# A change to a kernel

A Trainium2 kernel in raw Bass. Each change is traced through the code before it is run; then its result is given, and at the end why.

## The inputs

From the reference program:

~~~python
kernel_name = 'mk_decoder_preln_d4_seqx_r8_30cd80'
~~~

The reference program's inputs, by name, type and shape:

~~~text
x: float32 [8, 128, 256]
ctx_2048: float32 [8, 128, 256]
mask_BxS2_if1: int32 [8, 128]
mask_BxS2_bk0: bool [8, 128]
L0_attn_Wu: float32 [256, 256]
L0_attn_bu: float32 [256]
L0_attn_Wv: float32 [256, 256]
L0_attn_bv: float32 [256]
L0_attn_Wg1: float32 [64, 256]
L0_attn_bg1: float32 [64]
L0_attn_Wg2: float32 [256, 64]
L0_attn_bg2: float32 [256]
L0_attn_conv_w: float32 [256, 1, 3]
L0_attn_conv_b: float32 [256]
L0_xattn_w: float32 [256]
L0_xattn_u: float32 [256]
L0_ffn_router_w: float32 [32, 256]
L0_ffn_gate_w: float32 [32, 96, 256]
L0_ffn_up_w: float32 [32, 96, 256]
L0_ffn_down_w: float32 [32, 256, 96]
L1_attn_Wq: float32 [256, 256]
L1_attn_Wk: float32 [256, 64]
L1_attn_Wv: float32 [256, 64]
L1_attn_Wo: float32 [256, 256]
L1_xattn_wq: float32 [256, 2048]
L1_xattn_wk: float32 [256, 512]
L1_xattn_wv: float32 [256, 512]
L1_xattn_wo: float32 [2048, 256]
L1_xattn_wk_ctx: float32 [256, 512]
L1_xattn_wv_ctx: float32 [256, 512]
L1_xattn_q_norm_w: float32 [128]
L1_xattn_k_norm_w: float32 [128]
L1_ffn_gate_w: float32 [256, 8]
L1_ffn_gate_b: float32 [8]
L1_ffn_expert_w: float32 [8, 256, 256]
L1_ffn_expert_b: float32 [8, 256]
L2_attn_W_in: float32 [256, 1288]
L2_attn_conv_w: float32 [768, 4]
L2_attn_conv_b: float32 [768]
L2_attn_dt_bias: float32 [8]
L2_attn_A_log: float32 [8]
L2_attn_D_param: float32 [8]
L2_attn_norm_w: float32 [512]
L2_attn_W_out: float32 [512, 256]
L2_xattn_w_q: float32 [256, 256]
L2_xattn_w_k: float32 [64, 256]
L2_xattn_w_v: float32 [64, 256]
L2_xattn_w_o: float32 [256, 256]
L2_xattn_b_o: float32 [256]
L2_ffn_w_gate: float32 [1024, 256]
L2_ffn_w_up: float32 [1024, 256]
L2_ffn_w_down: float32 [256, 1024]
L3_attn_in_proj_w: float32 [2112, 256]
L3_attn_conv1d_weight: float32 [1536, 1, 4]
L3_attn_conv1d_bias: float32 [1536]
L3_attn_z_bias: float32 [512]
L3_attn_D: float32 [64]
L3_attn_out_proj_w: float32 [256, 512]
L3_ffn_Wr: float32 [16, 256]
L3_ffn_br: float32 [16]
L3_ffn_W1: float32 [1024, 256]
L3_ffn_W2: float32 [256, 1024]
~~~

## The kernel

This version passes the check below. Parts that the changes do not touch are left out, as marked.

~~~python
from contextlib import ExitStack
import numpy as np
import concourse.bass as bass
from concourse import mybir
P = 128
NB = 8
D = 256
N = NB * P
G = 512
BANKS = 8
NEG = -1e30
LOW, IMM = -3.0e38, -3.3e38
# ... lines 13 to 15 left out
F32 = mybir.dt.float32
BF16 = mybir.dt.bfloat16
CST = dict(ident=128, tri=128, strict=128, ones=128, causal=128, cos1=128, sin1=128,
           cosx=128, sinx=128, nf=512, first=128, blk=4)
VEC = dict(bu=2, bv=2, bg1=1, bg2=2, cw0=6, cb0=2, w=2, u=2, rw0=64, qn=1, kn=1, qns=1, kns=1,
           cw2=24, cb2=6, nw2=4, cw3=48, cb3=12, gate_b=8, dt_bias=8, A_log=8, D2=8, D3=64,
           br=16, z_bias=4, b_o=256, eps5=1, eps6=1, one=1, zero=1)
W_L0A = dict(WuT=512, WvT=512, g1T=128, g2T=256)
W_QUAD = dict(gate_up=4 * 384, down=3 * 256)
W_L1A = dict(q=512, qs=512, k=512, ks=512, v=128, o=512)
W_L1X = dict(q=4096, k=1024, v=1024, kc=1024, vc=1024, o=4096)
W_L1F = dict(gate=16, e=4096)
W_L2A = dict(inp=2 * 1288, out=1024)
W_L2X = dict(q=512, k=512, v=128, o=512)
W_L2F = dict(gate=2048, up=2048, down=2048)
W_L3A = dict(inp=2 * 2112, out=1024)
W_L3F = dict(r=32, w1=2048, w2=2048)
NE = 32
EI = 96
KV, XH = 4, 16
UNITS = NB * 8
ROUNDS = -(-UNITS // 3)
EXP_COLS = 640
QUADS = NE // 4
QUAD_COLS = sum(W_QUAD.values())
# ... lines 41 to 47 stand in the diff
ARENA_B = 12288
V_WINDOWS = sum(W_L1A.values())
def offsets(sizes):
    at, out = 0, {}
    for name, n in sizes.items():
        out[name] = (at, at + n)
        at += n
    return out, at
def plans():
    ln = [("ln", g, c) for g in range(2) for c in range(2)]
    out = [("o", bp) for bp in range(4)]
    p = {}
    guv = [[(k, rc, g) for g in range(2) for k in ("gate", "u", "v")] for rc in range(2)]
    p["l0a"] = ln + [("h", g) for g in range(2)] + guv[0] + [("ctx", g, c) for g in range(2) for c in range(2)] + guv[1] + out
    l = list(ln)
    for b in range(NB + 2):
        if b < NB:
            l += [("kc", b), ("vc", b)]
        if b >= 2:
            l += [("kt", b - 2)]
    p["l0x"] = l + out
    l = list(ln) + [("r",), ("rt",)] + [("acc", bp) for bp in range(4)]
    for m in range(CHUNKS):
        l += [(k, m, g) for g in range(2) for k in ("gate", "up")]
        l += [("wt",)] if m == 0 else []
# ... lines 73 to 192 left out
def build(nc, a, out):
    plan = plans()
    job_of, bank_of, use_of = banks(plan)
    with ExitStack() as ctx:
# ... lines 197 to 204 left out
        XN = sb("XN", NB * D)
# ... lines 206 to 232 left out
        down_done, side_by_side = sem("down_done"), sem("side_by_side")
        y_out = sem("y_out")
        ctx_w_in, kc_in, vc_in = sem("ctx_w_in"), [sem(f"kc_in{i}") for i in range(2)], [sem(f"vc_in{g}") for g in range(2)]
        parked = [sem(f"parked{i}") for i in range(3)]
        k_park = nc.dram_tensor("k_park", (NB, P, G), F32, kind="Internal").ap()
        v_park = nc.dram_tensor("v_park", (NB, P, G), F32, kind="Internal").ap()
        x_final = sem("x_final")
        class Handoff:
            def __init__(self, name):
                self.sem, self.given, self.taken = sem(name), 0, 0
            def give(self):
                self.given += 1
                return 1
            def next(self):
                self.taken += 1
                return self.taken
        act_to_pe, dve_to_pe = Handoff("act_to_pe"), Handoff("dve_to_pe")
        act_to_dve, dve_to_act = Handoff("act_to_dve"), Handoff("dve_to_act")
        dve_to_pool, pool_to_dve, pool_own = Handoff("dve_to_pool"), Handoff("pool_to_dve"), sem("pool_own")
        tables_ready, queries_out = sem("tables_ready"), Handoff("queries_out")
        halves_ready, steps_ready, rates_ready = sem("halves_ready"), sem("steps_ready"), sem("rates_ready")
        half_steps, turned, head_squares, head_roots = Handoff("half_steps"), Handoff("turned"), Handoff("head_squares"), Handoff("head_roots")
        to_turn, key_normed, key_rooted = Handoff("to_turn"), Handoff("key_normed"), Handoff("key_rooted")
        key_squares, key_roots, scaled_keys, to_park = Handoff("key_squares"), Handoff("key_roots"), Handoff("scaled_keys"), Handoff("to_park")
        weight_sums, weight_scales, weights_ready = sem("weight_sums"), sem("weight_scales"), sem("weights_ready")
# ... lines 258 to 264 stand in the diff
        def stepper(name):
            own, latest = Handoff(name), []
            def step(to=own):
                if isinstance(to, int):
                    latest[:] = [bank_free[bank_of[to]], use_of[to] + 1]
                else:
                    to.give()
                    latest[:] = [to.sem, to.given]
                return latest[0], 1
            return step, lambda: tuple(latest)
        dve_step, dve_last = stepper("dve_own")
        act_step, act_last = stepper("act_own")
        def bank(j, rows=P, cols=G):
            return PS[0:rows, bank_of[j] * G:bank_of[j] * G + cols]
        def full(j):
            return bank_full[bank_of[j]], use_of[j] + 1
        def freed(j):
            return bank_free[bank_of[j]], use_of[j] + 1
        block = ctx.enter_context(nc.Block())
        MAGIC = float(3 << 22)
        def r3(ap, b):
            return ap.rearrange("p (a b) -> p a b", b=b)
        def xt(c, lo, hi, T=None):
            return (T or XT)[:, c * N + lo:c * N + hi]
        sm = lambda lo, n: small[:, lo:lo + n]
# ... lines 290 to 294 left out
        def wk(lo, n, p0=0, p1=P):
            return work[p0:p1, lo:lo + n]
        def wkb(lo, n, p0=0, p1=P):
            return work[p0:p1, lo:lo + n // 2].bitcast(BF16)
# ... lines 299 to 303 left out
        parts, parts_t, pick = wkb(16384, NB * 96), wkb(16896, N, 0, 96), wkb(17408, 1024, 0, 96)
# ... lines 305 to 348 left out
        def l3a_step(n):
            return XN[:, (n % 4) * G:(n % 4 + 1) * G] if n % 4 < 2 else wk(15360 + (n % 4 - 2) * G, G)
# ... lines 351 to 354 left out
        def l2f_normed(g):
            return C[:, 0:1024] if g == 0 else XN[:, 1024:2048]
        def l2f_whole(g):
            return C[:, 1024:1536].bitcast(BF16) if g == 0 else wkb(8704, 1024)
        def l2f_xt(g):
            return C[:, 1536:2048].bitcast(BF16) if g == 0 else wkb(9216, 1024)
# ... lines 361 to 364 left out
        from_half = XN[:, 1024:2048]
        def l1x_p(u):
            return wk(16384, 1024) if u % 2 == 0 else XN[:, 0:1024]
        def l1x_pt(u):
            return wk(17408, 1024) if u % 2 == 0 else XN[:, 1024:2048]
# ... lines 370 to 446 left out
        def _(pool):
            both = WA[:, V_WINDOWS:V_WINDOWS + 2072 + 56]
            pool_steps = [1]
            nc.gpsimd.memset(sm(112, 4), -0.5).then_inc(pool_own, 1)
            pool.wait_ge(pool_own, 1)
            nc.gpsimd.memset(head_power, -0.5).then_inc(pool_own, 1)
            pool.wait_ge(pool_own, 2)
            pool_steps[0] += 1
            def roots():
                for g in range(2):
                    pool.wait_ge(dve_to_pool.sem, dve_to_pool.next())
                    var = r3(sm(64 + 8 * g, 8), 2)[:, :, 1]
                    nc.gpsimd.tensor_scalar(sm(116 + 4 * g, 4), var, 1e-5, None, ALU.add).then_inc(pool_own, 1)
                    pool_steps[0] += 1
                    pool.wait_ge(pool_own, pool_steps[0])
                    nc.gpsimd.tensor_tensor(sm(88 + 4 * g, 4), sm(116 + 4 * g, 4), sm(112, 4), ALU.pow).then_inc(pool_to_dve.sem, pool_to_dve.give())
# ... lines 463 to 481 left out
            for b in range(NB):
                pool.wait_ge(key_squares.sem, key_squares.next())
                nc.gpsimd.tensor_scalar(sm(320 + 4 * b, 4), sm(288 + 4 * b, 4), 1.0 / P, 1e-6, ALU.mult, ALU.add).then_inc(pool_own, 1)
                pool_steps[0] += 1
                pool.wait_ge(pool_own, pool_steps[0])
                nc.gpsimd.tensor_tensor(sm(352 + 4 * b, 4), sm(320 + 4 * b, 4), sm(112, 4), ALU.pow).then_inc(key_roots.sem, key_roots.give())
# ... lines 488 to 501 left out
            def turn(q, cos, sin):
# ... lines 503 to 505 left out
                nc.gpsimd.tensor_tensor(h(t, 0), h(q, 64), bc(sin, 64, 64), ALU.mult).then_inc(pool_own, 1)
                nc.gpsimd.tensor_tensor(h(t, 64), h(q, 0), bc(sin, 0, 64), ALU.mult).then_inc(pool_own, 1)
                pool_steps[0] += 2
                pool.wait_ge(pool_own, pool_steps[0])
                nc.gpsimd.tensor_tensor(q, q, bc(cos, 0, P), ALU.mult).then_inc(pool_own, 1)
                pool_steps[0] += 1
                pool.wait_ge(pool_own, pool_steps[0])
                nc.gpsimd.tensor_tensor(q, q, t, ALU.add).then_inc(pool_own, 1)
                pool_steps[0] += 1
                pool.wait_ge(pool_own, pool_steps[0])
            pool.wait_ge(wb_in, 16)
            pool.wait_ge(key_rooted.sem, key_rooted.next())
            for w in range(8):
# ... lines 519 to 527 left out
                if w == 0:
                    pool.sem_inc(turned.sem, turned.give())
                else:
                    nc.gpsimd.tensor_tensor(kk, kk, r3(l1x_root, P), ALU.mult).then_inc(turned.sem, turned.give())
                lo = w % 4 * 16
                pool.wait_ge(head_squares.sem, head_squares.next())
                nc.gpsimd.tensor_scalar(sm(768 + lo, 16), sm(768 + lo, 16), P * 1e-6, None, ALU.add).then_inc(pool_own, 1)
                pool_steps[0] += 1
                pool.wait_ge(pool_own, pool_steps[0])
                nc.gpsimd.tensor_tensor(sm(640 + lo, 16), sm(768 + lo, 16), head_power, ALU.pow).then_inc(head_roots.sem, head_roots.give())
# ... lines 538 to 546 left out
            for b in range(NB):
                pool.wait_ge(gate_squares.sem, gate_squares.next())
                nc.gpsimd.tensor_scalar(sm(144 + b, 1), sm(144 + b, 1), 1.0 / 512, 1e-5, ALU.mult, ALU.add).then_inc(pool_own, 1)
                pool_steps[0] += 1
                pool.wait_ge(pool_own, pool_steps[0])
                nc.gpsimd.tensor_tensor(sm(152 + b, 1), sm(144 + b, 1), sm(112, 1), ALU.pow).then_inc(gate_roots.sem, gate_roots.give())
# ... lines 553 to 555 left out
            for i, n in enumerate(("gate", "up", "down")):
                w = W(WB, W_L2F, n)
                for step in range(3):
                    if done:
                        pool.wait_ge(weights_ready, done)
                    if step == 0:
                        ins = nc.gpsimd.tensor_scalar(w, w, sm(139 + i, 1), MAGIC, ALU.mult, ALU.add)
                    elif step == 1:
                        ins = nc.gpsimd.tensor_scalar(w, w, MAGIC - 1.0, MAGIC + 1.0, ALU.max, ALU.min)
                    else:
                        ins = nc.gpsimd.tensor_scalar(wq[:, i * 2048:(i + 1) * 2048], w, MAGIC, None, ALU.subtract)
                    ins.then_inc(weights_ready, 1)
                    done += 1
            def next_step(ins):
                ins.then_inc(pool_own, 1)
                pool_steps[0] += 1
                pool.wait_ge(pool_own, pool_steps[0])
            for g in range(2):
                pool.wait_ge(dve_to_pool.sem, dve_to_pool.next())
                var, rstd, t = r3(sm(64 + 8 * g, 8), 2)[:, :, 1], sm(88 + 4 * g, 4), sm(116 + 4 * g, 4)
                next_step(nc.gpsimd.tensor_scalar(t, var, 1e-5, None, ALU.add))
                nc.gpsimd.tensor_tensor(rstd, t, sm(112, 4), ALU.pow).then_inc(pool_to_dve.sem, pool_to_dve.give())
                pool.wait_ge(pool_to_dve.sem, pool_to_dve.given)
                next_step(nc.gpsimd.tensor_tensor(t, var, rstd, ALU.mult))
                next_step(nc.gpsimd.tensor_tensor(t, t, rstd, ALU.mult))
                next_step(nc.gpsimd.tensor_scalar(t, t, 1e-6, None, ALU.add))
                nc.gpsimd.tensor_tensor(sm(152 + 4 * g, 4), t, sm(112, 4), ALU.pow).then_inc(rms_to_dve.sem, rms_to_dve.give())
            def hidden_rms(g):
                t = sm(116 + 4 * g, 4)
                pool.wait_ge(squares_to_pool.sem, 4 * g + 4)
                next_step(nc.gpsimd.tensor_scalar(t, sm(144 + 4 * g, 4), 1.0 / 1024, 1e-6, ALU.mult, ALU.add))
# ... lines 587 to 618 stand in the diff
                scale(b)
            roots()
            pool.wait_ge(halves_ready, 2)
            pool.wait_ge(steps_ready, 1)
            pool.wait_ge(*full(job_of["l3a", "ln", 1, 1]))
            for half in range(2):
                lo, other = 64 * half, 64 - 64 * half
                nc.gpsimd.tensor_copy(dt_exchanged[lo:lo + 64, :], wk(14336, 512, other, other + 64)).then_inc(halves_ready, 1)
                pool.wait_ge(halves_ready, 3 + half)
            for i in range(4):
                nc.gpsimd.memset(l3a_x(i), 0.0).then_inc(windows_zero, 1)
            for g in range(2):
                if g:
                    pool.wait_ge(*full(job_of["l3a", "yb", 0, 7]))
                for i in range(4):
                    lo = 14336 + (4 * g + i) * 64
                    nc.gpsimd.tensor_copy(r3(wk(10240 + i * G, G), 8), wk(lo, 64).unsqueeze(2).to_broadcast([P, 64, 8])).then_inc(rates_ready, 1)
                for u in range(32):
                    n = 32 * g + u
                    if n >= 4:
                        pool.wait_ge(*full(job_of["l3a", "seg", (n - 4) // 32, (n - 4) % 32]))
                    steps = dt_exchanged[:, n * 8:n * 8 + 8] if n % 2 else wk(14336 + n * 8, 8)
                    nc.gpsimd.tensor_tensor(r3(l3a_step(n), 64), steps.unsqueeze(2).to_broadcast([P, 8, 64]),
                                            tri_halves.unsqueeze(1).to_broadcast([P, 8, 64]), ALU.mult).then_inc(half_steps.sem, half_steps.give())
# ... lines 643 to 645 left out
        def _(pe):
# ... lines 647 to 668 left out
            def ln(layer, halves=(0, 1)):
                transposes(layer, "ln", XN, True, halves)
# ... lines 671 to 691 left out
            def quantised_transposes(layer, g):
                pe.wait_ge(whole_input.sem, whole_input.next())
                o = begin(layer, "qt", g).bitcast(BF16)
                for c in range(2):
                    for i in range(4):
                        ins = nc.tensor.transpose(o[:, c * G + i * P:c * G + (i + 1) * P], l2f_whole(g)[:, i * D + c * P:i * D + (c + 1) * P], identb[:, :])
                end(ins)
            def heads(layer, wo, pad):
                kbd = r3(wk(0, 8 * N), N)
                for key in heads_plan(SUMS_AT if layer == "l2x" else None):
# ... lines 702 to 709 left out
                    if key[0] == "s":
# ... lines 711 to 723 left out
                        for u, o in zip(units, os):
                            r, b, c = 32 * (u % 4), u // 8, u // 4 % 2
                            end(mm(r3(o, P), XN[r:r + 32, c * N + b * P:c * N + (b + 1) * P],
# ... lines 727 to 1019 left out
            for b in range(NB + 4):
                if b < NB:
                    pe.wait_ge(decay_steps.sem, decay_steps.next())
                    for hh in range(2):
                        o = begin("l2a", "seg", b, hh)
                        end(mm(o, cst("strict"), XN[:, (b % 2) * 1024 + hh * G:(b % 2) * 1024 + (hh + 1) * G], True, True))
# ... lines 1026 to 1056 left out
                        o = begin("l2x", n, c, g)
                        end(from_xt(o, P, g, lambda cc: w2(n, cc * D + c * P, cc * D + c * P + P), T))
            values("l2x", w2("v"), CT)
            pe.wait_ge(act_to_pe.sem, act_to_pe.next())
            pe.wait_ge(act_to_pe.sem, act_to_pe.next())
            for g in range(2):
                o = begin("l2x", "mask", g)
                for i in range(4):
                    ins = mm(o[:, i * P:(i + 1) * P], onesb[:, :], pad1[:, (4 * g + i) * P:(4 * g + i + 1) * P], True, True)
                end(ins)
            for g in range(2):
                pe.wait_ge(*freed(J("l2x", "mask", g)))
            heads("l2x", w2("o"), masks)
            pe.wait_ge(weights_ready, 9)
            for what, b in quantised_order():
                if what == "qt":
                    quantised_transposes("l2f", 1)
                if what == "in":
                    g, t = b // 4, b % 4 * P
                    for h in range(2):
                        for i, n in enumerate(("gate", "up")):
                            o = begin("l2f", n, b, h)
                            for c in range(2):
                                pe.wait_ge(*freed(J("l2f" if g else "l2x", "qt", g)))
                                ins = mm(o, l2f_xt(g)[:, c * G + t:c * G + t + P],
# ... lines 1082 to 1088 stand in the diff
                        ins = nc.tensor.transpose(o[:, m * P:(m + 1) * P], wkb(14336, 8192)[:, b * 1024 + m * P:b * 1024 + (m + 1) * P],
                                                  identb[:, :])
                    end(ins)
                if what == "o":
                    o = begin("l2f", "o", b)
                    pe.wait_ge(*freed(J("l2f", "ht", b)))
                    ht = XT[:, :].bitcast(BF16)
                    for m in range(8):
                        ins = mm(o[:, 0:D], ht[:, (b % 4) * 1024 + m * P:(b % 4) * 1024 + (m + 1) * P],
                                 wq[:, 4096 + m * D:4096 + (m + 1) * D], m == 0, m == 7)
                    end(ins)
            ln("l3a")
            pe.wait_ge(wa_in, 80)
            wi, wo = W(WA, W_L3A, "inp"), W(WA, W_L3A, "out")
            o = begin("l3a", "dt")
            need_xt("l3a", 0)
            need_xt("l3a", 1)
            for b in range(NB):
                for c in range(2):
                    ins = mm(o[:, b * 64:(b + 1) * 64], xt(c, b * P, (b + 1) * P), wi[:, c * 2112 + 2048:c * 2112 + 2112], c == 0, c == 1)
            end(ins)
            for g in range(2):
                for cc in range(12):
                    o = begin("l3a", "c", cc, g)
                    end(from_xt(o, P, g, lambda c: wi[:, c * 2112 + cc * P:c * 2112 + (cc + 1) * P]))
# ... lines 1114 to 1228 left out
            for k in range(2, 16 + 4):
                if k < 16:
                    hidden_units(*hidden_order()[k])
                if k == 5:
                    o = begin("l3f", "mt").bitcast(BF16)
                    pe.wait_ge(dve_to_pe.sem, dve_to_pe.next())
                    for b in range(NB):
                        ins = nc.tensor.transpose(o[0:16, b * P:(b + 1) * P], wkb(8192, 128)[:, b * 16:(b + 1) * 16], identb[:, :])
                    end(ins)
                for m, g in masks_at(k):
                    o = begin("l3f", "m", m, g)
                    pe.wait_ge(*freed(J("l3f", "mt")))
                    end(mm(o, wkb(8768, 1024, 0, 16)[:, 2 * m * 64:(2 * m + 2) * 64], wkb(8256, 1024, 0, 16)[:, g * G:(g + 1) * G], True, True))
# ... lines 1242 to 1250 left out
        def _(act):
# ... lines 1252 to 1263 left out
            def normalise(g):
                act.wait_ge(dve_to_act.sem, dve_to_act.next())
                for b in (4 * g + 1, 4 * g + 3):
                    f(XN[:, b * D:(b + 1) * D], X[:, b * D:(b + 1) * D], ACT.Identity,
                      bias=sm(80 + b, 1), scale=sm(88 + b, 1)).then_inc(*act_step(act_to_pe))
# ... lines 1269 to 1297 left out
            def evict_to(j, scale=None):
# ... lines 1299 to 1303 left out
                if scale is None:
                    f(ctx_out(n), bank(j), ACT.Copy).then_inc(*act_step(j))
                else:
                    f(ctx_out(n), bank(j), ACT.Copy, scale=scale).then_inc(*act_step(j))
                act.wait_ge(*act_last())
                act.sem_inc(to_park.sem, to_park.give())
            for b in range(NB + 2):
# ... lines 1311 to 1318 left out
                if 1 <= b <= NB:
# ... lines 1320 to 1322 left out
                    for kv in range(KV):
                        f(ctx_keys(x)[:, kv * P:(kv + 1) * P], bank(j)[:, kv * P:(kv + 1) * P], ACT.Copy,
                          scale=sm(352 + 4 * x + kv, 1)).then_inc(*act_step(*([scaled_keys] if kv == KV - 1 else [])))
# ... lines 1326 to 1344 left out
                for q in range(QUADS):
                    if m == max(0, 3 * q - 1):
                        for g in range(2):
                            j = J("l0f", "wr", q, g)
                            act.wait_ge(*full(j))
                            if q >= 2 and g == 0:
                                act.wait_ge(dve_to_act.sem, dve_to_act.next())
                            f(l0f_w(q)[:, g * G:(g + 1) * G], bank(j), ACT.Copy).then_inc(*act_step(j))
            def values(layer):
                j = J(layer, "v")
                act.wait_ge(windows_zero, 1 if layer == "l1a" else 2)
                act.wait_ge(*full(j))
                f(ones_window[:, 24:32], cst("ones")[:, 0:8], ACT.Copy).then_inc(*act_step())
                act.wait_ge(*act_last())
                f(r3(v_windows[:, 24:24 + 2048], 32)[:, :, 0:8], r3(bank(j), 8), ACT.Copy).then_inc(*act_step(act_to_pe))
                act.wait_ge(*act_last())
                act.sem_inc(bank_free[bank_of[j]], 1)
            def block_keys(layer, c, g, src, *to):
                for i in range(4):
                    f(wk((4 * c + i) * N + g * G, G), src, ACT.Copy, scale=cst("blk")[:, i:i + 1]).then_inc(*act_step(*(to if i == 3 else ())))
            def input_norm(g):
                act.wait_ge(input_roots.sem, input_roots.next())
                for i in range(4):
                    b = 4 * g + i
                    f(l2f_normed(g)[:, i * D:(i + 1) * D], X[:, b * D:(b + 1) * D], ACT.Identity,
                      bias=sm(80 + b, 1), scale=sm(88 + b, 1)).then_inc(*act_step(*([input_normed] if i == 3 else [])))
            def input_whole(g):
                act.wait_ge(scaled_input.sem, scaled_input.next())
                f(l2f_whole(g), l2f_normed(g), ACT.Identity, bias=less_magic).then_inc(*act_step(whole_input))
            def quantised_evac(layer, g):
                j = J(layer, "qt", g)
                act.wait_ge(*full(j))
                f(l2f_xt(g), bank(j).bitcast(BF16), ACT.Copy).then_inc(*act_step(j))
            def heads(layer):
                for key in heads_plan(SUMS_AT if layer == "l2x" else None):
                    if key[0] == "ws":
                        continue
                    if key[0] == "qt":
                        quantised_evac("l2x", 0)
                        continue
                    if layer == "l2x" and key[0] == "s" and key[1] == QUANT_AT[0]:
                        input_norm(0)
                    if layer == "l2x" and key[0] == "s" and key[1] == QUANT_AT[3]:
                        input_whole(0)
                    u, j = key[1], J(layer, *key)
                    if layer == "l2x" and key[0] == "s" and key[1] in (3, 9, 15):
                        i = (key[1] - 3) // 6
                        act.wait_ge(wb_in, 48)
                        if i:
                            act.wait_ge(weight_sums, i)
                        f(WB[:, 9216:9216 + 2048], W(WB, W_L2F, ("gate", "up", "down")[i]), ACT.Abs, accum_out=sm(128 + i, 1)).then_inc(weight_sums, 1)
                    if key[0] == "s":
                        act.wait_ge(dve_to_act.sem, dve_to_act.next())
                        if u >= 8:
                            act.wait_ge(*full(J(layer, "t", u - 8)))
                        for h in range(4):
# ... lines 1401 to 1427 left out
            act.sem_inc(act_to_pe.sem, act_to_pe.give())
            heads("l1a")
            ln("l1x")
            for t in range(-4, 34):
                w, r = t // 4 + 1, t % 4
                if 0 <= t < 32:
                    for s_ in range(2):
# ... lines 1435 to 1438 left out
                        for i in range(2):
                            q = 2 * s_ + i
                            f(l1x_p(t)[:, q * D:(q + 1) * D], bank(j)[:, i * D:(i + 1) * D], ACT.Exp,
                              bias=sm(704 + (t % 4) * 16 + 4 + q, 1), scale=sm(640 + (t // 4 % 4) * 16 + r * 4 + q, 1),
# ... lines 1443 to 1445 left out
                if w < 8:
# ... lines 1447 to 1457 left out
                    if r == sums_of_keys_at(w):
                        j = J("l1x", "k2", w)
                        act.wait_ge(*full(j))
                        f(l1x_root, bank(j), ACT.Sqrt, bias=vec("eps6"), scale=1.0 / P).then_inc(*act_step(key_normed))
# ... lines 1462 to 1502 left out
            for n in range(32):
# ... lines 1504 to 1506 left out
                for i in range(2):
                    f(t[:, i * D:(i + 1) * D], t[:, i * D:(i + 1) * D], ACT.Relu,
                      scale=wk(5376, 64)[:, (2 * bp + i) * 8 + e:(2 * bp + i) * 8 + e + 1]).then_inc(*act_step(*([act_to_dve] if i else [])))
# ... lines 1510 to 1513 left out
            def own_tap(j, dst, tap, bias):
                act.wait_ge(*full(j))
                f(dst, bank(j), ACT.Identity, scale=tap, bias=bias).then_inc(*act_step(act_to_dve))
            def softplus(lo, n, rates=None):
# ... lines 1518 to 1520 left out
                f(wk(lo + n, n), wk(lo + n, n), ACT.Exp, scale=-1.0).then_inc(*act_step())
# ... lines 1522 to 1566 left out
            for c in range(2):
                for g in range(2):
                    j = J("l2x", "q", c, g)
                    act.wait_ge(*full(j))
                    f(XN[:, c * N + g * G:c * N + (g + 1) * G], bank(j), ACT.Copy, scale=float(8 ** -0.5)).then_inc(*act_step(j))
# ... lines 1572 to 1575 left out
            act.sem_inc(act_to_pe.sem, act_to_pe.give())
            heads("l2x")
            def gates(b):
                for h in range(2):
# ... lines 1580 to 1582 left out
                        act.wait_ge(*freed(J("l2f", "up", b - 2, h)))
                    if h == 0 and b % 4 == 0:
                        act.wait_ge(input_scales.sem, input_scales.next())
                    f(l2f_gate(b)[:, h * G:(h + 1) * G], bank(j), ACT.Silu, scale=sm(184 + b, 1)).then_inc(*act_step(act_to_dve))
            squared = []
            def squares(b):
                for h in range(2):
                    act.wait_ge(*freed(J("l2f", "up", b, h)))
                if b >= 2:
                    act.wait_ge(*squared[b - 2])
                f(wk(11264 if b % 2 == 0 else 13312, 1024), wk(b * 1024, 1024), ACT.Square,
                  accum_out=sm(144 + b, 1)).then_inc(*act_step(squares_to_pool))
                squared.append(act_last())
            def whole(b):
                act.wait_ge(scaled_hidden.sem, scaled_hidden.next())
                f(wkb(14336, 8192)[:, b * 1024:(b + 1) * 1024], wk(b * 1024, 1024), ACT.Identity, bias=less_magic).then_inc(*act_step(whole_by_act))
            def hidden_evac(b):
                j = J("l2f", "ht", b)
                act.wait_ge(*full(j))
                if b >= 4:
                    act.wait_ge(*full(J("l2f", "o", b - 4)))
                f(XT[:, :].bitcast(BF16)[:, (b % 4) * 1024:(b % 4 + 1) * 1024], bank(j).bitcast(BF16), ACT.Copy).then_inc(*act_step(j))
            gates(0)
            gates(1)
            squares(0)
# ... lines 1608 to 1615 stand in the diff
            squares(4)
            whole(0)
# ... lines 1618 to 1626 stand in the diff
            f(h4, h4, ACT.Identity, scale=sm(168 + 4, 1), bias=plus_magic).then_inc(*act_step())
            act.wait_ge(*act_last())
            f(wkb(14336, 8192)[:, 4 * 1024:5 * 1024], h4, ACT.Identity, bias=less_magic).then_inc(*act_step(whole_by_act))
            whole(5)
            hidden_evac(4)
            whole(6)
            whole(7)
            hidden_evac(6)
            ln("l3a")
            softplus(13312, 512)
            for g in range(2):
                for cc in range(13):
                    if cc < 12:
                        own_tap(J("l3a", "c", cc, g), wk(cc * G, G), vec("cw3", cc * 4 + 3), vec("cb3", cc))
                    if cc >= 1:
                        act.wait_ge(dve_to_act.sem, dve_to_act.next())
                        t = wk((cc - 1) * G, G)
                        f(t, t, ACT.Silu).then_inc(*act_step(*([act_to_pe] if cc == 12 else [])))
                for cc in range(4):
                    j = J("l3a", "z", 4 * g + cc)
                    act.wait_ge(*full(j))
                    f(wk(8192 + cc * G, G), bank(j), ACT.Silu, bias=vec("z_bias", cc)).then_inc(*act_step(j))
                j = J("l3a", "ea", g)
                act.wait_ge(*full(j))
# ... lines 1651 to 1676 left out
            for g in range(2):
                act.wait_ge(dve_to_act.sem, dve_to_act.next())
                f(wk(g * G, G), wk(g * G, G), ACT.Exp, scale=1.0 / 16).then_inc(*act_step(act_to_dve))
                act.wait_ge(*act_last())
                act.sem_inc(act_to_pe.sem, act_to_pe.give())
# ... lines 1682 to 1691 left out
            for k, (m, g) in enumerate(hidden_order()):
# ... lines 1693 to 1697 left out
                if k == 5:
                    j = J("l3f", "mt")
                    act.wait_ge(*full(j))
                    f(wkb(8256, 1024, 0, 16), bank(j, 16).bitcast(BF16), ACT.Copy).then_inc(*act_step(j))
        @block.vector
        def _(dve):
# ... lines 1704 to 1712 left out
            def roots(g, *to):
                mean = r3(sm(64 + 8 * g, 8), 2)[:, :, 0]
                dve.wait_ge(pool_to_dve.sem, pool_to_dve.next())
                v.scalar_tensor_tensor(sm(80 + 4 * g, 4), mean, -1.0, sm(88 + 4 * g, 4), ALU.mult, ALU.mult).then_inc(*dve_step(*to))
            def normalise(b, *to):
                v.tensor_scalar(XN[:, b * D:(b + 1) * D], X[:, b * D:(b + 1) * D],
                                sm(64 + 2 * b, 1), sm(88 + b, 1), ALU.subtract, ALU.mult).then_inc(*dve_step(*to))
# ... lines 1720 to 1741 left out
            v.memset(less_magic, -MAGIC).then_inc(*dve_step())
            v.memset(plus_magic, MAGIC).then_inc(*dve_step())
# ... lines 1744 to 1806 left out
            v.scalar_tensor_tensor(sm(134, 2), vec("u"), 0.0, sm(132, 2), ALU.min, ALU.subtract).then_inc(*dve_step())
# ... lines 1808 to 1854 left out
            def softmax_top(j, n, k, wt, bias=None):
# ... lines 1856 to 1859 left out
                v.tensor_tensor(r3(lg, n), r3(bank(j, P, NB * n), n),
                                sm(96, NB).unsqueeze(2).to_broadcast([P, NB, n]), ALU.subtract).then_inc(*dve_step(dve_to_act))
# ... lines 1862 to 1888 left out
            for part in range(1, 3):
                rest = wk(5632, NB * NE)
                v.tensor_tensor(r3(rest, NE), r3(wt if part == 1 else rest, NE), r3(parts, 96)[:, :, 32 * part - 32:32 * part], ALU.subtract).then_inc(*dve_step())
# ... lines 1892 to 1894 left out
            for m in range(CHUNKS):
# ... lines 1896 to 1911 left out
                if m % 3 == 2 and q + 2 < QUADS:
                    dve.wait_ge(*dve_last())
                    dve.sem_inc(dve_to_act.sem, dve_to_act.give())
# ... lines 1915 to 1935 left out
            def dequant(g, at, i, *to):
                v.tensor_scalar(sm(at + 4 * g, 4), sm(160 + 4 * g, 4), 1.0 / 127.0, wm[:, i:i + 1], ALU.mult, ALU.mult).then_inc(*dve_step(*to))
            def quantise_input(g, step):
                normed = l2f_normed(g)
# ... lines 1940 to 1943 left out
                        dve.wait_ge(pool_to_dve.sem, pool_to_dve.next())
                        for b in range(4, NB):
                            normalise(b)
                if step == 1:
                    if g == 0:
                        dve.wait_ge(input_normed.sem, input_normed.next())
                    v.tensor_reduce(sm(160 + 4 * g, 4), r3(normed, D), AX.X, ALU.max, apply_absolute_value=True).then_inc(*dve_step())
                    activation_scales(g)
                    dequant(g, 184, 0)
                    dequant(g, 192, 1, input_scales)
                if step == 2:
                    for i in range(4):
                        xb = normed[:, i * D:(i + 1) * D]
                        v.tensor_scalar(xb, xb, sm(168 + 4 * g + i, 1), MAGIC, ALU.mult, ALU.add).then_inc(*dve_step(*([scaled_input] if i == 3 and g == 0 else [])))
                dve.wait_ge(*dve_last())
            def products(b):
                for h in range(2):
                    dve.wait_ge(act_to_dve.sem, act_to_dve.next())
                    dve.sem_inc(bank_free[bank_of[J("l2f", "gate", b, h)]], 1)
                    j = J("l2f", "up", b, h)
                    dve.wait_ge(*full(j))
                    v.scalar_tensor_tensor(wk(b * 1024 + h * G, G), bank(j), sm(192 + b, 1), l2f_gate(b)[:, h * G:(h + 1) * G],
                                           ALU.mult, ALU.mult).then_inc(*dve_step(j))
            def maxima(b):
# ... lines 1968 to 1973 stand in the diff
                dve.sem_inc(hidden_scales.sem, hidden_scales.give())
                dequant(g, 200, 2)
                dve.wait_ge(*dve_last())
            def hidden_evac(b):
                j = J("l2f", "ht", b)
                dve.wait_ge(*full(j))
                if b >= 4:
                    dve.wait_ge(*full(J("l2f", "o", b - 4)))
                v.tensor_copy(XT[:, :].bitcast(BF16)[:, (b % 4) * 1024:(b % 4 + 1) * 1024], bank(j).bitcast(BF16)).then_inc(*dve_step(j))
            def heads(layer):
                for key in heads_plan(SUMS_AT if layer == "l2x" else None):
                    if key[0] == "qt":
                        continue
                    if key[0] == "s":
                        u = key[1]
                        if layer == "l2x" and u in QUANT_AT:
                            quantise_input(0, QUANT_AT.index(u))
                        j = J(layer, "s", u)
                        dve.wait_ge(*full(j))
                        if u >= 8:
                            dve.wait_ge(*freed(J(layer, "s", u - 8)))
                        v.tensor_reduce(sm(704 + (u % 8) * 4, 4), r3(bank(j), P), AX.X, ALU.max, negate=True).then_inc(*dve_step(dve_to_act))
                    elif key[0] == "t":
                        u = key[1]
# ... lines 1998 to 2032 left out
            for g in range(2):
# ... lines 2034 to 2043 left out
                for c in range(2):
                    scale = float(8 ** -0.5)
                    dst = XN[:, c * N + g * G:c * N + (g + 1) * G]
                    j = J("l1a", "qs", c, g)
                    dve.wait_ge(*full(j))
                    v.scalar_tensor_tensor(r3(t, P), r3(bank(j), P), scale, tb(cst("sin1")), ALU.mult, ALU.mult).then_inc(*dve_step(j))
                    j = J("l1a", "q", c, g)
                    v.scalar_tensor_tensor(r3(dst, P), r3(bank(j), P), scale, tb(cst("cos1")), ALU.mult, ALU.mult).then_inc(*dve_step(j))
# ... lines 2052 to 2185 left out
            for g in range(2):
                for cc in range(6):
                    if (g, cc) == (1, 2):
# ... lines 2189 to 2192 left out
                        dve.sem_inc(dve_to_act.sem, dve_to_act.give())
# ... lines 2194 to 2205 left out
            for b in range(NB + 5):
                if b < NB:
                    if b >= 2:
                        dve.wait_ge(*full(J("l2a", "seg", b - 2, 1)))
                    v.tensor_tensor(r3(XN[:, (b % 2) * 1024:(b % 2 + 1) * 1024], P), b8(am[:, b * 8:(b + 1) * 8], P),
# ... lines 2211 to 2228 left out
                if 2 <= b < NB + 2:
# ... lines 2230 to 2238 left out
                    dve.sem_inc(dve_to_act.sem, dve_to_act.give())
                    dve.wait_ge(*dve_last())
                if b >= 5:
                    dve.wait_ge(gate_roots.sem, gate_roots.next())
                    scaled_residual("l2a", b - 5, 152)
            dve.wait_ge(*dve_last())
            ln("l2x")
            v.tensor_tensor(r3(X[:, :], D), r3(X[:, :], D), vec("b_o").unsqueeze(1).to_broadcast([P, NB, D]), ALU.add).then_inc(*dve_step())
            dve.wait_ge(*dve_last())
            for g in range(2):
                j = J("l2x", "mask", g)
                dve.wait_ge(*full(j))
                v.tensor_tensor(r3(masks[:, g * G:(g + 1) * G], P), r3(bank(j), P), cst("causal").unsqueeze(1).to_broadcast([P, 4, P]),
                                ALU.add).then_inc(*dve_step(j))
            heads("l2x")
            products(0)
            quantise_input(1, 0)
            products(1)
            quantise_input(1, 1)
            products(2)
            products(3)
            for b in range(4):
                maxima(b)
            products(4)
            hidden_factors(0)
            products(5)
            maxima(4)
# ... lines 2266 to 2274 stand in the diff
            scaled_residual("l2f", 1, 200)
            scaled_residual("l2f", 2, 200)
            scaled_residual("l2f", 3, 200)
            hidden_evac(5)
            scaled_residual("l2f", 4, 200)
            hidden_evac(7)
            for b in range(5, NB):
                scaled_residual("l2f", b, 200)
            dve.wait_ge(*dve_last())
            ln("l3a")
            raw, dt, rx = wk(13312, 512), wk(14336, 512), wk(14848, 512)
            j = J("l3a", "dt")
            dve.wait_ge(*full(j))
            v.tensor_copy(raw, bank(j)).then_inc(*dve_step(dve_to_act))
            dve.wait_ge(*dve_last())
            dve.sem_inc(bank_free[bank_of[j]], 1)
            dve.wait_ge(*dve_last())
            dve.wait_ge(act_to_dve.sem, act_to_dve.next())
            v.scalar_tensor_tensor(dt, raw, 0.0, wk(13824, 512), ALU.max, ALU.add).then_inc(*dve_step())
            dve.wait_ge(*dve_last())
            v.reciprocal(rx, dt).then_inc(*dve_step())
            dve.wait_ge(*dve_last())
            v.tensor_tensor(r3(rx, 64), r3(rx, 64), vec("D3").unsqueeze(1).to_broadcast([P, NB, 64]), ALU.mult).then_inc(*dve_step())
            dve.wait_ge(*dve_last())
# ... lines 2299 to 2301 left out
            for g in range(2):
# ... lines 2303 to 2306 left out
                for i in range(4):
                    b = 4 * g + i
                    xb = bank(J("l3a", "x", b))
                    v.tensor_tensor(r3(wk(i * G, G), 8), r3(xb, 8), b8(rx[:, b * 64:(b + 1) * 64], 8), ALU.mult).then_inc(*dve_step())
                    v.tensor_tensor(r3(l3a_xa(i), 8), r3(xb[0:64, :], 8),
                                    to_end[:, i * 64:(i + 1) * 64].unsqueeze(2).to_broadcast([64, 64, 8]), ALU.mult).then_inc(*dve_step(dve_to_act))
                dve.wait_ge(*dve_last())
                dve.sem_inc(dve_to_pe.sem, dve_to_pe.give())
# ... lines 2315 to 2370 left out
            for g in range(2):
# ... lines 2372 to 2375 left out
                v.tensor_tensor(r3(wk(g * G, G), P), r3(bank(j), P), b8(sm(128 + 4 * g, 4), P), ALU.subtract).then_inc(*dve_step(dve_to_act))
# ... lines 2377 to 2409 left out
            v.tensor_tensor(r3(lg, 16), r3(lg, 16), b8(sm(128, 8), 16), ALU.subtract).then_inc(*dve_step(dve_to_act))
# ... lines 2411 to 2419 left out
            v.tensor_copy(r3(wkb(8768, 1024, 0, 16), 64), cst("ident", 0, 16)[:, 0:16].unsqueeze(2).to_broadcast([16, 16, 64])).then_inc(*dve_step())
            v.tensor_scalar(r3(wkb(8192, 128), 16), r3(vals, width)[:, :, 0:16], IMM, None, ALU.is_equal).then_inc(*dve_step(dve_to_pe))
# ... lines 2422 to 2515 left out
~~~

## The check

Each version is built for the chip and then run in the instruction-level simulator with its race detector on. The run must end, and the outputs must be finite and agree with the reference within bounds. A version can fail by a data race, a semaphore race, a deadlock, NaN or inf, wrong values, a read of memory that it has not written, or a refusal by the build. The simulator fills memory that was never written with NaN and refuses most reads of bytes that still belong to an earlier tile. The race detector takes semaphore waits and drains, with what follows from them, as order. Queue order serves between TensorE's matmuls and transposes, except in the row-tile case below; on another engine it does not order a compute instruction's write after an earlier compute instruction's read, whatever the distance. It also counts as data races, when nothing orders them, two engines on one PSUM bank and 32-partition quadrant, reads included; two matmuls from different row tiles of one tiling mode into one bank and quadrant; and two Pool instructions in which different Q7 cores both read or both write the same 16 partitions, the cores being counted from each operand's start partition. A wait on an engine's compute instruction covers its earlier compute instructions. Most reads of SBUF or PSUM bytes last written under another tensor's name are refused, padding included.

## Change 1, to the kernel above

~~~diff
--- before.py
+++ after.py
@@ -41,7 +41,7 @@
 QUAD_SLOTS = 4
 CHUNKS = 3 * QUADS
 L1F_NORM = 21
-POOL_WHOLE = (1, 2, 3)
+DVE_WHOLE = (2, 3)
 QUANT_AT = (54, 57, 60, 63)
 SUMS_AT = 7
 ARENA_A = 5632
@@ -258,7 +258,7 @@
         gate_squares, gate_roots = Handoff("gate_squares"), Handoff("gate_roots")
         squares_to_pool, rms_to_dve = Handoff("squares_to_pool"), Handoff("rms_to_dve")
         input_scales, scaled_hidden = Handoff("input_scales"), Handoff("scaled_hidden")
-        whole_by_pool, whole_by_act = Handoff("whole_by_pool"), Handoff("whole_by_act")
+        whole_by_dve, whole_by_act, scaled_for_dve = Handoff("whole_by_dve"), Handoff("whole_by_act"), Handoff("scaled_for_dve")
         input_normed, scaled_input, whole_input = Handoff("input_normed"), Handoff("scaled_input"), Handoff("whole_input")
         input_roots, hidden_scales = Handoff("input_roots"), Handoff("hidden_scales")
         decay_steps, decayed_scores, gated_y = Handoff("decay_steps"), Handoff("decayed_scores"), Handoff("gated_y")
@@ -587,32 +587,12 @@
                 nc.gpsimd.tensor_tensor(sm(152 + 4 * g, 4), t, sm(112, 4), ALU.pow).then_inc(rms_to_dve.sem, rms_to_dve.give())
             def scale(b):
                 h = wk(b * 1024, 1024)
-                ins = nc.gpsimd.tensor_scalar(h, h, sm(168 + b, 1), MAGIC, ALU.mult, ALU.add)
-                if b in POOL_WHOLE:
-                    next_step(ins)
-                else:
-                    ins.then_inc(scaled_hidden.sem, scaled_hidden.give())
-            def whole(b):
-                nc.gpsimd.tensor_scalar(wkb(14336, 8192)[:, b * 1024:(b + 1) * 1024], wk(b * 1024, 1024), MAGIC, None,
-                                        ALU.subtract).then_inc(whole_by_pool.sem, whole_by_pool.give())
-            pool.wait_ge(input_scales.sem, 2)
-            for b in range(4, NB):
-                xb = XN[:, b * D:(b + 1) * D]
-                ins = nc.gpsimd.tensor_scalar(xb, xb, sm(168 + b, 1), MAGIC, ALU.mult, ALU.add)
-                if b < NB - 1:
-                    ins.then_inc(pool_own, 1)
-                    pool_steps[0] += 1
-            next_step(ins)
-            nc.gpsimd.tensor_scalar(l2f_whole(1), l2f_normed(1), MAGIC, None, ALU.subtract).then_inc(whole_input.sem, whole_input.give())
+                to = scaled_for_dve if b in DVE_WHOLE else scaled_hidden
+                nc.gpsimd.tensor_scalar(h, h, sm(168 + b, 1), MAGIC, ALU.mult, ALU.add).then_inc(to.sem, to.give())
             hidden_rms(0)
             pool.wait_ge(hidden_scales.sem, hidden_scales.next())
-            scale(0)
-            scale(1)
-            whole(1)
-            scale(2)
-            whole(2)
-            scale(3)
-            whole(3)
+            for b in range(4):
+                scale(b)
             hidden_rms(1)
             pool.wait_ge(hidden_scales.sem, hidden_scales.next())
             for b in range(5, NB):
@@ -1082,7 +1062,7 @@
                                          wq[:, i * 2048 + c * 1024 + h * G:i * 2048 + c * 1024 + (h + 1) * G], c == 0, c == 1)
                             end(ins)
                 if what == "ht":
-                    whole = whole_by_pool if b in POOL_WHOLE else whole_by_act
+                    whole = whole_by_dve if b in DVE_WHOLE else whole_by_act
                     pe.wait_ge(whole.sem, whole.next())
                     o = begin("l2f", "ht", b).bitcast(BF16)
                     for m in range(8):
@@ -1608,8 +1588,9 @@
             gates(2)
             squares(1)
             gates(3)
+            input_whole(1)
+            squares(2)
             quantised_evac("l2f", 1)
-            squares(2)
             squares(3)
             gates(4)
             gates(5)
@@ -1618,9 +1599,11 @@
             gates(6)
             hidden_evac(0)
             gates(7)
+            whole(1)
             squares(5)
             squares(6)
             squares(7)
+            hidden_evac(1)
             hidden_evac(2)
             h4 = wk(4 * 1024, 1024)
             act.wait_ge(hidden_scales.sem, 2)
@@ -1968,6 +1951,9 @@
                 for h in range(2):
                     dve.wait_ge(*freed(J("l2f", "up", b, h)))
                 v.tensor_reduce(sm(160 + b, 1), wk(b * 1024, 1024), AX.X, ALU.max, apply_absolute_value=True).then_inc(*dve_step())
+            def hidden_whole(b):
+                dve.wait_ge(scaled_for_dve.sem, scaled_for_dve.next())
+                v.tensor_scalar(wkb(14336, 8192)[:, b * 1024:(b + 1) * 1024], wk(b * 1024, 1024), MAGIC, None, ALU.subtract).then_inc(*dve_step(whole_by_dve))
             def hidden_factors(g):
                 activation_scales(g)
                 dve.wait_ge(*dve_last())
@@ -2266,9 +2252,10 @@
             products(6)
             maxima(5)
             products(7)
+            hidden_whole(2)
             maxima(6)
             maxima(7)
-            hidden_evac(1)
+            hidden_whole(3)
             scaled_residual("l2f", 0, 200)
             hidden_factors(1)
             hidden_evac(3)
~~~

### Trace

1. The hunks, in order.
 - Constants: `POOL_WHOLE = (1, 2, 3)` becomes `DVE_WHOLE = (2, 3)`.
 - Semaphores: `whole_by_pool` goes; `whole_by_dve` and `scaled_for_dve` arrive.
 - Pool: `scale(b)` signals `scaled_for_dve` for b = 2, 3, else `scaled_hidden`. Pool's `whole(b)` goes. The block that scaled `XN` blocks 4..7 and wrote `l2f_whole(1)` goes, with its wait on `input_scales` at 2 and its give of `whole_input`.
 - PE: the "ht" wait selects `whole_by_dve` or `whole_by_act`.
 - ACT: `input_whole(1)` added after `gates(3)`; `squares(2)` moves before `quantised_evac("l2f", 1)`; `whole(1)` and `hidden_evac(1)` added.
 - DVE: `hidden_whole(b)` defined and called for 2 and 3; `hidden_evac(1)` removed.

2. Hidden handoffs, counted. Pool gives `scaled_hidden` for b = 0, 1, then 5, 6, 7: five gives. ACT takes them in `whole(0)`, `whole(1)`, `whole(5)`, `whole(6)`, `whole(7)`: five takes, same order. `scaled_for_dve` is given for b = 2, 3 and taken by `hidden_whole(2)`, `hidden_whole(3)`. `whole_by_act` is given for 0, 1, 4, 5, 6, 7, and PE takes it for exactly those blocks; the block 4 give is the `h4` path, `act_step(whole_by_act)`. The counts match.

3. Evacuations of "ht". ACT now has 0, 1, 2, 4, 6; DVE has 3, 5, 7. Each of the eight blocks is evacuated once, and `act_step(j)` or `dve_step(j)` frees the bank. Both engines are legal here: the Trainium skill's PSUM page lets ScalarE and VectorE read PSUM at any dtype aligned to its element size, and the destination is SBUF.

4. Operands of `hidden_whole`. It reads fp32 `wk(b * 1024, 1024)` and writes bf16 `wkb(14336, 8192)[:, b * 1024:...]` with `MAGIC` as an immediate, one SBUF input, so a legal VectorE form. For b = 2 the read is `work` columns 2048 to 3071, and the write 15360 to 15871, disjoint. The read is guarded by `scaled_for_dve`, given by the Pool instruction that wrote those columns. For b = 3 the same with 3072 to 4095 and 15872 to 16383.

5. The removed Pool block did three things. It waited `input_scales` at 2, it ran `ALU.mult, ALU.add` with `sm(168 + b, 1), MAGIC` over `XN[:, b * D:(b + 1) * D]` for b = 4..7, and it subtracted `MAGIC` into `l2f_whole(1)` with a give of `whole_input`. Its third act is taken over by `input_whole(1)`, whose body is `f(l2f_whole(g), l2f_normed(g), ACT.Identity, bias=less_magic).then_inc(*act_step(whole_input))`. Question: who now does the second act, and who signals it?

6. `input_whole(1)` begins with `act.wait_ge(scaled_input.sem, scaled_input.next())`. The takes of `scaled_input`: `input_whole(0)` runs inside `heads("l2x")` at key 63 (`QUANT_AT[3]`) and takes 1. `input_whole(1)` comes after `gates(3)`, later on ACT, and takes 2. The wait is therefore for the value 2.

7. The gives of `scaled_input`. The only printed one is in `quantise_input`, step 2: `dve_step(*([scaled_input] if i == 3 and g == 0 else []))`. With g = 0 and i = 3 it gives once. With g = 1 the list is empty, so even a step 2 call for g = 1 would increment only `dve_own`. The diff leaves this line as it is.

8. The calls of `quantise_input`. In `heads("l2x")`, `quantise_input(0, QUANT_AT.index(u))` runs for u = 54, 57, 60, 63, that is steps 0, 1, 2, 3; step 2 gives the single increment. After the heads, DVE runs `products(0)`, `quantise_input(1, 0)`, `products(1)`, `quantise_input(1, 1)`, `products(2)`, `products(3)`, four `maxima`, `products(4)`, `hidden_factors(0)`, `products(5)`, `maxima(4)`, `products(6)`, `maxima(5)`, `products(7)`, `hidden_whole(2)`. No `quantise_input(1, 2)` stands in that run, and the hunk adds none. Before the change the Pool block supplied that step for g = 1, hence the `g == 0` condition.

9. Could a left-out line give it? Lines 1940 to 1943 sit in the opening part of `quantise_input`, before `if step == 1`. The Pool stretch that did the scaling is wholly inside the hunk, and nothing there names `scaled_input`. The printed lines leave the semaphore at 1 against a wait for 2.

10. What stalls. ACT waits at `input_whole(1)` and issues nothing behind it: no `squares(2)`, no `gates(4)`. DVE passes `products(3)` and the first four maxima, then `products(4)` waits on `act_to_dve` for `gates(4)`, which ACT has not reached. Pool waits in `hidden_rms(0)` on `squares_to_pool` at 4; only `squares(0)` and `squares(1)` were issued. PE's `quantised_transposes("l2f", 1)` waits for the second `whole_input`, whose only remaining giver is the blocked ACT instruction. No running engine can raise `scaled_input`.

11. Does a race come earlier? Before the stall, ACT runs the same instructions as before, and DVE's prefix up to `products(4)` is unchanged. Pool has lost accesses there and gained none. The new DVE writes and `whole(1)` lie behind the stall, so no earlier new access is found.

12. A second consequence sits behind the same hole: `XN` blocks 4..7 would never be multiplied by `sm(168 + b)` nor shifted by `MAGIC`, so the wrong numbers would follow had the wait passed. The run does not reach that point, because the wait in step 6 is met first on every schedule. The forecast is a hang: ACT waits for ever for `scaled_input` to reach 2.

Verdict before the run: it deadlocks (chance of passing: 3 in 100).

### Result

The version deadlocked.

~~~text
DeadlockException: Deadlock detected!
simulate(): machine quiescent with 18 timeline(s) still parked — deadlock:
  core 0 I-11609: parked on SemWait { wait: SyncWait { sync_type: semaphore, id: 179, ant_name: Some("scaled_input"), wait_mode: sem_ge_imm, wait_value: Some(2), wait_reg: None }, receive_overhead_ns: 8 }
  core 0 I-15142: parked on SemWait { wait: SyncWait { sync_type: semaphore, id: 145, ant_name: Some("act_to_dve"), wait_mode: sem_ge_imm, wait_value: Some(132), wait_reg: None }, receive_overhead_ns: 11 }
  core 0 I-178: parked on SemWait { wait: SyncWait { sync_type: semaphore, id: 105, ant_name: Some("bank_full5"), wait_mode: sem_ge_imm, wait_value: Some(133), wait_reg: None }, receive_overhead_ns: 0 }
  core 0 I-6393: parked on SemWait { wait: SyncWait { sync_type: semaphore, id: 180, ant_name: Some("whole_input"), wait_mode: sem_ge_imm, wait_value: Some(2), wait_reg: None }, receive_overhead_ns: 12 }
  core 0 I-767: parked on SemWait { wait: SyncWait { sync_type: semaphore, id: 171, ant_name: Some("squares_to_pool"), wait_mode: sem_ge_imm, wait_value: Some(4), wait_reg: None }, receive_overhead_ns: 35 }
[cut]
~~~

## Trying a fix

Steps 7 and 8 found it: `scaled_input` stays at 1, so ACT's I-11609 waits for 2. The waits for `act_to_dve` 132, `whole_input` 2 and `squares_to_pool` 4 follow, as in step 10. The repair must supply both the scaling of `XN` blocks 4..7 and its signal.

~~~diff
--- before.py
+++ after.py
@@ -1938,5 +1938,5 @@
                     for i in range(4):
                         xb = normed[:, i * D:(i + 1) * D]
-                        v.tensor_scalar(xb, xb, sm(168 + 4 * g + i, 1), MAGIC, ALU.mult, ALU.add).then_inc(*dve_step(*([scaled_input] if i == 3 and g == 0 else [])))
+                        v.tensor_scalar(xb, xb, sm(168 + 4 * g + i, 1), MAGIC, ALU.mult, ALU.add).then_inc(*dve_step(*([scaled_input] if i == 3 else [])))
                 dve.wait_ge(*dve_last())
             def products(b):
@@ -2243,4 +2243,5 @@
             quantise_input(1, 1)
             products(2)
+            quantise_input(1, 2)
             products(3)
             for b in range(4):
~~~

DVE scales all four blocks after step 1 has ended with its own wait, and the last increment raises `scaled_input` to 2. No new wait on another engine stands before it. The main risk lies behind the stall: `whole(1)` and `hidden_whole(2)` now follow `gates(7)` and `products(7)`, so an unprinted `quantised_order` that transposes block 1 or 2 earlier could deadlock. A hidden overlap in `work` is less likely. Chance of passing: 83 in 100.

The patched version passed the check.

The run shows that `scaled_input` reaches 2 and that the outputs agree with the reference within bounds, which fits blocks 4 to 7 of `XN` being scaled again; the patched version was not run on a chip. The order in `quantised_order` does not deadlock. The patch cures the fault and keeps the whole change: the change had already taken the scaling of those blocks off Pool, and the patch gives it to DVE. Neither edit was tested alone.

## Why change 1 failed

The deciding rule is in the code: a wait for at least a count on a `Handoff` needs as many gives as its value, and `next()` raises that value at each take whether or not a give exists. Before the change, `input_whole(0)` was the sole printed take. Pool scaled the second half and subtracted `MAGIC` itself, ordered by its own `next_step(ins)`. A chip would hang too, since the Trainium skill's page on debugging hangs names unsatisfiable semaphore waits as a cause; not run on a chip.

The trace in hindsight. The forecast was right, and by the real cause. Steps 6 to 8 decided it, and they hold. Step 9 rested on left-out lines, "Could a left-out line give it?"; the message settles that no unseen line gave the second increment. Step 10's waits for PE and Pool are both in the message; that the `act_to_dve` wait belongs to `products(4)` is likely, not named. The second fault of step 12, unscaled `XN` blocks 4 to 7, is absent from the patched version, where `quantise_input(1, 2)` on DVE multiplies and shifts them.

To carry over. When a block is moved to another engine and a helper is reused for a second trip, count the gives of each semaphore the helper takes, including the condition on the give (here `g == 0`), and check that every operation of the removed block has a new owner.
